# A change to a kernel

A Trainium2 kernel in raw Bass. Each change is traced through the code before it is run; then its result is given, and at the end why.

## The inputs

From the reference program:

~~~python
kernel_name = 'mk_conv_seq_d1_conv_nhwc768_r4_406329'
_drawn_inputs = setup_inputs
def setup_inputs(seed: int=0):
    np.random.seed(seed)
    _w = jnp.asarray
    def _rec_inputs():
        import jax
        import jax.numpy as jnp
        _gk = jax.random.key(seed)
        x = -0.0002221 + 1 * jax.random.normal(jax.random.fold_in(_gk, 1), (8, 16, 16, 192), jnp.float32)
        return x
    x = _rec_inputs()
    def _L0_conv_setup():
        import jax, jax.numpy as jnp
        import numpy as np
        B, H, W, C = (8, 16, 16, 192)
        HEADS = 12
        KD = C // HEADS
        WS = 14
        MLP_DIM = 768
        EPS = 1e-06
        def layer_norm(x, g, b):
            mu = jnp.mean(x, axis=-1, keepdims=True)
            var = jnp.var(x, axis=-1, keepdims=True)
            return (x - mu) * jax.lax.rsqrt(var + EPS) * g + b
        key = jax.random.key(seed)
        ks = jax.random.split(key, 10)
        s = 0.02
        return {'x': jax.random.normal(ks[0], (B, H, W, C), jnp.float32), 'ln1_g': jnp.ones((C,), jnp.float32), 'ln1_b': jnp.zeros((C,), jnp.float32), 'qkv_w': jax.random.normal(ks[1], (C, 3 * C), jnp.float32) * s, 'qkv_b': jnp.zeros((3 * C,), jnp.float32), 'proj_w': jax.random.normal(ks[2], (C, C), jnp.float32) * s, 'proj_b': jnp.zeros((C,), jnp.float32), 'rel_h': jax.random.normal(ks[3], (2 * WS - 1, KD), jnp.float32) * s, 'rel_w': jax.random.normal(ks[4], (2 * WS - 1, KD), jnp.float32) * s, 'ln2_g': jnp.ones((C,), jnp.float32), 'ln2_b': jnp.zeros((C,), jnp.float32), 'mlp_w1': jax.random.normal(ks[5], (C, MLP_DIM), jnp.float32) * s, 'mlp_b1': jnp.zeros((MLP_DIM,), jnp.float32), 'mlp_w2': jax.random.normal(ks[6], (MLP_DIM, C), jnp.float32) * s, 'mlp_b2': jnp.zeros((C,), jnp.float32)}
    _L0_conv_all = _L0_conv_setup()
    _L0_conv_in = {k: v for k, v in _L0_conv_all.items() if k in ('ln1_g', 'ln1_b', 'qkv_w', 'qkv_b', 'proj_w', 'proj_b', 'rel_h', 'rel_w', 'ln2_g', 'ln2_b', 'mlp_w1', 'mlp_b1', 'mlp_w2', 'mlp_b2')}
    del _L0_conv_all
    return {'x': x, 'L0_conv_ln1_g': _L0_conv_in['ln1_g'], 'L0_conv_ln1_b': _L0_conv_in['ln1_b'], 'L0_conv_qkv_w': _L0_conv_in['qkv_w'], 'L0_conv_qkv_b': _L0_conv_in['qkv_b'], 'L0_conv_proj_w': _L0_conv_in['proj_w'], 'L0_conv_proj_b': _L0_conv_in['proj_b'], 'L0_conv_rel_h': _L0_conv_in['rel_h'], 'L0_conv_rel_w': _L0_conv_in['rel_w'], 'L0_conv_ln2_g': _L0_conv_in['ln2_g'], 'L0_conv_ln2_b': _L0_conv_in['ln2_b'], 'L0_conv_mlp_w1': _L0_conv_in['mlp_w1'], 'L0_conv_mlp_b1': _L0_conv_in['mlp_b1'], 'L0_conv_mlp_w2': _L0_conv_in['mlp_w2'], 'L0_conv_mlp_b2': _L0_conv_in['mlp_b2']}
def setup_inputs(seed=0):
    import zlib
    import numpy as np
    out = dict(_drawn_inputs(seed))
    spreads = {'L0_conv_ln1_g': (1.0, 0.6),
     'L0_conv_ln1_b': (0.0, 0.8),
     'L0_conv_qkv_b': (0.0, 0.283),
     'L0_conv_proj_b': (0.0, 0.1),
     'L0_conv_ln2_g': (1.0, 0.6),
     'L0_conv_ln2_b': (0.0, 0.8),
     'L0_conv_mlp_b1': (0.0, 0.279),
     'L0_conv_mlp_b2': (0.0, 0.1)}
    factors = {'L0_conv_qkv_w': 6.735, 'L0_conv_rel_h': 8.0, 'L0_conv_rel_w': 8.0}
    for name, (base, spread) in spreads.items():
        noise = np.random.default_rng([zlib.crc32(name.encode()), seed]).standard_normal(out[name].shape)
        drawn = base * np.exp(spread * noise) if base else spread * noise
        out[name] = jnp.asarray(drawn.astype(out[name].dtype))
    for name, factor in factors.items():
        out[name] = (out[name] * factor).astype(out[name].dtype)
    return out
~~~

## The kernel

This version passes the check below. Parts that the changes do not touch are left out, as marked.

~~~python
from contextlib import ExitStack
import concourse.bass as bass
from concourse import mybir
F32 = mybir.dt.float32
F32R = mybir.dt.float32r
ACT = mybir.ActivationFunctionType
ALU = mybir.AluOpType
AX = mybir.AxisListType
B, H, W, C = 8, 16, 16, 192
HEADS = 12
KD = C // HEADS
WS = 14
MLP = 768
EPS = 1e-6
NIMG = H * W
T = B * NIMG
P = 128
NT = T // P
CHUNK = 512
NCH = T // CHUNK
WIN = WS * WS
HALF = WIN // 2
SIDE = WS * (W - WS)
REST = NIMG - WIN
MAIN = B * WIN
PAIR = 2 * REST
NP = B // 2
PADS = T
KCOLS = T + WIN
R_BIAS = 3 * KD
R_MASK = R_BIAS + 4 * WS
ROWS = P
R_MAX = ROWS - 2
MASKED = -1.0e30
A8 = 8
VD = KD + 1
QUAD = 2 * WIN + PAIR
RING = 3
LEAD = 3
def natural(ap, img0, n):
    return ap[:, img0 * NIMG:(img0 + n) * NIMG].rearrange("p (i h w) -> p i h w", i=n, h=H)
def images_of(group):
    first = 4 * (group % 2) + group // 2
    return first, first + 2
def rest(ap):
    return ap[:, MAIN:T].rearrange("p (i t) -> p i t", i=B)
def window_attention_block(nc, x, qkv_w, proj_w, mlp_w1, mlp_w2, vectors, rows, rel, kconst, qconst, selector,
# ... lines 48 to 50 left out
    with ExitStack() as ctx:
        base = -(-nc.sbuf_base // 32) * 32
        def room(at, *tensors):
            placed = []
            for name, shape, *dt in tensors:
                placed.append(nc.alloc_sbuf_tensor_at(name, shape, dt[0] if dt else F32, offset=at))
                n = 4
                for k in shape[1:]:
                    n *= k
                at += -(-n // 32) * 32
            assert at <= nc.sbuf_usable_end, (at, nc.sbuf_usable_end)
            return at, placed
        def sem(name):
            return ctx.enter_context(nc.semaphore(name))
        ps = ctx.enter_context(nc.psum_tensor("ps", [P, 8, 512], F32))
# ... lines 66 to 73 left out
            ("kop0", [ROWS, KCOLS], F32R), ("kop1", [ROWS, KCOLS], F32R))
        split, (hl0, hl1, hl2, bias8, bias4) = room(
            end, ("hl0", [P, 2, T]), ("hl1", [P, 2, KCOLS]), ("hl2", [P, 2, KCOLS]), ("bias8", [P, 2, 2, T]),
            ("bias4", [P, 2, T]))
        hl = (hl0, hl1, hl2)
        hi, lo = [a[:, 0] for a in hl], [a[:, 1] for a in hl]
        bias = (bias8[:, 0], bias8[:, 1], bias4)
        late, (xres, xn2, h2h, h2l, h2s, b1, gl, w10, w10h, w10l, w11, w11s, w11l, w2t, wp0, wp1, on0, rb,
               sel_in, sel) = room(
            end, ("xres", [P, NT, C]), ("xn2", [P, NT, C]), ("h2h", [P, 2, CHUNK], F32R), ("h2l", [P, 2, CHUNK], F32R),
            ("h2s", [P, 2, CHUNK], F32R), ("b1", [P, 6]), ("gl", [P, 2, 6, CHUNK]), ("w10", [P, MLP]),
            ("w10h", [P, MLP], F32R), ("w10l", [P, MLP], F32R),
            ("w11", [P, MLP]), ("w11s", [P, MLP], F32R), ("w11l", [C - P, MLP], F32R), ("w2t", [P, 6, C]),
            ("wp0", [P, C]), ("wp1", [C - P, C]), ("on0", [P, T]), ("rb", [P, 2, C]),
            ("sel_in", [2 * A8, 2, P]), ("sel", [2 * A8, 2, P], F32R))
        assert late <= split
        gl_at = end + 2 * 4 * NT * C + 3 * 8 * CHUNK + 32
        _, (ht0, ht1, xf0, xf2, xf1, wq0, wq1, relc, reld8, wpe0, wpe1, vb, reld4) = room(
            split, ("ht0", [P, T]), ("ht1", [C - P, T]), ("xf0", [P, T]), ("xf2", [P, T]),
            ("xf1", [P, T]), ("wq0", [P, 3 * C]), ("wq1", [C - P, 3 * C]), ("relc", [P, 2, 2 * WS - 1]),
            ("reld8", [P, 2, 2 * WS - 1, A8]), ("wpe0", [P, C]), ("wpe1", [C - P, C]), ("vb", [P, 2, P]),
            ("reld4", [P, 2, 2 * WS - 1, HEADS - A8]))
        den_parts = kst.rearrange("p (g l c) -> p g l c", g=4, l=2)
        xt = bias8[:, 0].rearrange("p l t -> p (l t)")[:, 0:NT * C].rearrange("p (t c) -> p t c", t=NT)
        htw = (bias4[:, 0], bias4[:, 1])
        _, (qop2, kop2, ppad, osb, prest, ot0, pm) = room(
            split, ("qop2", [ROWS, T], F32R), ("kop2", [ROWS, KCOLS], F32R), ("ppad", [P, 2, B * REST]),
            ("osb", [P, 2, QUAD]), ("prest", [PAIR, B * REST]), ("ot0", [P, T]), ("pm", [P, 4, 2, 2 * WIN]))
        _, (on1,) = room(split, ("on1", [C - P, T]))
        rd = nc.alloc_sbuf_tensor_at("rd", [2 * A8, 2, T], F32R, offset=gl_at)
        ot1 = nc.alloc_sbuf_tensor_at("ot1", [C - P, T], F32, offset=gl_at + 2 * 4 * T)
        qop, kop = (qop0, qop1, qop2), (kop0, kop1, kop2)
        xf = (xf0, xf1, xf2)
        s = {n: sem(n) for n in (
            "w_in", "rel_in", "x0_in", "x1_in", "x2_in", "x3_in", "kst_in", "bs_ready", "var_ready",
            "std_ready", "rstd_ready", "xn_ready", "tp_done", "ht0_ready", "ht1_ready", "proj_done", "xf_ready",
            "hi_ready", "lo_ready", "bias_done", "bhi_ready", "blo_ready", "v_done", "v_ready", "op_in",
            "op_in1", "op_in2", "s_done", "max_ready", "mt_done", "shift_ready", "shift_in", "shift_in1",
            "st_done", "exp_done", "pv_done", "osb_ready", "o_in", "o_in1", "late_in", "rden_ready", "bc_done",
            "on_ready", "pr_done", "pr8_done", "x2_ready", "st2_var", "st2_std", "st2_rstd", "xn2_ready",
            "tp2_done", "h2h_ready", "h2l_ready", "w1_split", "m1_done", "gl_ready", "m2_done", "y_ready",
            "y_out", "chain_dve", "xpb_ready", "parts_ready", "rest_shift_in", "rest_shift_in1", "last_out_in",
            "vec_in", "wpe_in", "vshift_ready", "vshift_done", "rest_hi_ready", "vb_ready", "rb_ready",
            "sel_ready", "b1_done", "b1_ready", "w1_high", "last_den_in", "hidden_in", "res_ready",
            "rd0_in", "rd1_in", "xb2_ready", "pads_ready", "c0_in", "c1_in", "c2_in", "reld_ready", "htw_ready",
            "xn_early", "v_zero", "p_zero", "low_in", "low_in1", "low_in2",
        )}
        op_in = [s["op_in"], s["op_in1"], s["op_in2"]]
        rest_shift_in = [s["rest_shift_in"], s["rest_shift_in1"]]
        low_in = [s["low_in"], s["low_in1"], s["low_in2"]]
        shift_in = [s["shift_in"], s["shift_in1"]]
        o_in = [s["o_in"], s["o_in1"]]
        const_in = [s["c0_in"], s["c1_in"], s["c2_in"]]
        x_in = [s["x0_in"], s["x1_in"], s["x2_in"], s["x3_in"]]
        G1A, B1A, G1B, B1B, G2A, B2A, G2B, B2B = range(8)
        BQKV = 8
        BM1 = 11
        SCL = 17
        BV = 20
        def place(h):
            if h < A8:
                return (0, KD * h), (1, KD * h)
            return (2, KD * (h - A8)), (2, 64 + KD * (h - A8))
# ... lines 137 to 141 left out
            def places(part):
                main = bias[min(kind, 2)][r0:r1, part]
                r = rest(main)
                main = main[:, 0:MAIN].rearrange("p (i h w) -> p i h w", i=B, h=WS)
                side = r[:, :, 0:SIDE].rearrange("p i (h w) -> p i h w", h=WS)
                low = r[:, :, SIDE:REST].rearrange("p i (h w) -> p i h w", w=W)
                if kind % 2 == 0:
                    main, side, low = (a.rearrange("p i h w -> p h i w") for a in (main, side, low))
                    return main[:, 4 * b:4 * b + n], side[:, 4 * b:4 * b + n], low
                main, side, low = (a.rearrange("p i h w -> p w i h") for a in (main, side, low))
                return main[:, 4 * b:4 * b + n], low[:, 4 * b:4 * b + 4], side
# ... lines 153 to 157 left out
        def score_bank(n):
            return (n + (n > 1) + (n > 9)) % 2
        REST_MAX_BANK, MAIN_MAX_BANK = 0, 1
        VALUE_BANKS = (2, 3, 6, 7)
        def spread_bank(j):
            return (1 + j) % 2
        def rest_views(tile_, src):
            o, n = rest(tile_), natural(src, 0, B)
            return ((o[:, :, 0:SIDE].rearrange("p i (h w) -> p i h w", h=WS), n[:, :, 0:WS, WS:W]),
                    (o[:, :, SIDE:REST].rearrange("p i (h w) -> p i h w", w=W), n[:, :, WS:H, :]))
        def output_rows(h):
            dst, r0 = (ot0, KD * h) if h < A8 else (ot1, KD * (h - A8))
            return [(den[32 * (h % 4):32 * (h % 4) + 32, h // 4], osb[KD:P:32, h % 2])] + [
                (dst[r0:r0 + KD, QUAD * j:QUAD * (j + 1)], osb[32 * j:32 * j + KD, h % 2]) for j in range(4)]
        def low_biases_loaded(h):
            return 32 * len(range(h, A8 - 1, -RING))
        def operands_loaded(h):
            return 16 * sum(5 if n < A8 else 6 for n in range(h % RING, h + 1, RING))
        N_LATE, N_HIDDEN = 6 * 16, 5 * 16
        block = ctx.enter_context(nc.Block())
        @block.sync
        def _(sp):
            def load_x(c):
                sp.dma_start(xt[:, 4 * c:4 * c + 4], x_tiles[:, 4 * c:4 * c + 4, :]).then_inc(x_in[c], 16)
            load_x(0)
            sp.dma_start(ident[:], ident_in).then_inc(s["vec_in"], 16)
            sp.dma_start(vec[:], vectors).then_inc(s["vec_in"], 16)
            load_x(1)
            for wt, r0, r1 in ((wq0, 0, P), (wq1, P, C)):
# ... lines 187 to 194 left out
            def lay_constants(slot):
                k, q = kop[slot].bitcast(F32), qop[slot].bitcast(F32)
                for dst, n, c0, w in ((0, B, 0, WIN), (MAIN, NP, WIN, PAIR), (PADS, 1, WIN + PAIR, WIN)):
                    sp.dma_start(k[R_BIAS:ROWS, dst:dst + n * w].rearrange("p (i t) -> p i t", i=n),
                                 kst[R_BIAS:ROWS, c0:c0 + w].unsqueeze(1).to_broadcast([ROWS - R_BIAS, n, w])
                                 ).then_inc(const_in[slot], 16)
                for dst, c0, w in ((0, 0, 2 * WIN), (MAIN, 2 * WIN, PAIR)):
                    sp.dma_start(q[R_MASK:ROWS, dst:dst + NP * w].rearrange("p (i t) -> p i t", i=NP),
                                 kst[0:ROWS - R_MASK, c0:c0 + w].unsqueeze(1).to_broadcast([ROWS - R_MASK, NP, w])
                                 ).then_inc(const_in[slot], 16)
# ... lines 205 to 235 left out
            lay_constants(1)
            sp.dma_start(wpe0[:], proj_w[0:P]).then_inc(s["wpe_in"], 16)
            sp.dma_start(wpe1[:], proj_w[P:C]).then_inc(s["wpe_in"], 16)
            load_operands(0)
            load_operands(1)
            sp.wait_ge(s["bias_done"], 8)
            sp.wait_ge(s["htw_ready"], 2 * NCH + 4)
            lay_constants(2)
            load_operands(2)
            sp.wait_ge(s["vshift_ready"], 1)
            for h in range(HEADS):
                if h and h + 2 < HEADS:
                    load_operands(h + 2)
                if h == HEADS - 3:
                    for n in range(HEADS - RING, HEADS):
                        sp.wait_ge(op_in[n % RING], operands_loaded(n))
                        sp.wait_ge(low_in[n % RING], low_biases_loaded(n))
                    for dst, src in ((sel_in[:], selector), (rb[:, 0], rows[0:1, :].to_broadcast([P, C])),
                                     (rb[:, 1], rows[1:2, :].to_broadcast([P, C])), (wp0[:], proj_w[0:P]),
                                     (xres[:, 0:NT // 2], x_tiles[:, 0:NT // 2]), (xres[:, NT // 2:NT], x_tiles[:, NT // 2:NT])):
                        sp.dma_start(dst, src).then_inc(s["late_in"], 16)
                if h == HEADS - 2:
                    sp.wait_ge(s["rden_ready"], 2)
                    for k in range(2):
                        for l in range(2):
                            sp.dma_start(rd[A8 * l + 4 * k:A8 * l + 4 * (k + 1), 0].bitcast(F32),
                                         den_parts[:, k, l]).then_inc(s["rd0_in"], 16)
                    for dst, src in ((wp1[:], proj_w[P:C]), (w10[:], mlp_w1[0:P]), (w11[0:C - P], mlp_w1[P:C]),
                                     (w11[C - P:P], mlp_w1[P:C]), (w2t[:], mlp_w2.rearrange("(m p) c -> p m c", p=P))):
                        sp.dma_start(dst, src).then_inc(s["hidden_in"], 16)
            sp.wait_ge(s["osb_ready"], 2 * HEADS)
            for n, (dst, src) in enumerate(output_rows(HEADS - 1)):
                sp.dma_start(dst, src).then_inc(s["last_out_in"] if n else s["last_den_in"], 16)
            sp.wait_ge(s["rden_ready"], 3)
            for l in range(2):
                sp.dma_start(rd[4 * l:4 * (l + 1), 1].bitcast(F32), den_parts[:, 2, l]).then_inc(s["rd1_in"], 16)
            for t in range(0, NT, 2):
                sp.wait_ge(s["y_ready"], t // 2 + 1)
                sp.dma_start(out_tiles[:, t:t + 2], xn2[:, t:t + 2]).then_inc(s["y_out"], 16)
            sp.wait_ge(s["y_out"], 16 * (NT // 2))
        @block.gpsimd
        def _(pool):
            g = nc.gpsimd
            def normalise(c):
                pool.wait_ge(x_in[c], 16)
                pool.wait_ge(s["rstd_ready"], c + 1)
                for k in range(4):
                    t = 4 * c + k
                    g.tensor_scalar(xt[:, 4 * c + k], xt[:, 4 * c + k], rstd[:, t:t + 1], nmr[:, t:t + 1],
                                    ALU.mult, ALU.add).then_inc(s["xn_ready"], 1)
            def split_lo(m, c):
                pool.wait_ge(s["hi_ready"], 3 * c + m + 1)
                n = slice(2 * c * WIN, 2 * (c + 1) * WIN)
                g.tensor_tensor(lo[m][:, n].rearrange("p (i h w) -> p i h w", i=2, h=WS).bitcast(F32R),
                                natural(xf[m], 2 * c, 2)[:, :, 0:WS, 0:WS],
                                hi[m][:, n].rearrange("p (i h w) -> p i h w", i=2, h=WS),
                                ALU.subtract).then_inc(s["lo_ready"], 1)
            def relative_tables():
                pool.wait_ge(s["rel_in"], 16 * A8)
                for d, nh in ((reld8, A8), (reld4, HEADS - A8)):
                    g.tensor_tensor(d[:].rearrange("p a r j -> p (a r) j"),
                                    relc[:].rearrange("p a r -> p (a r)").unsqueeze(2).to_broadcast([P, 2 * (2 * WS - 1), nh]),
                                    vec[:, 24:24 + nh].unsqueeze(1).to_broadcast([P, 2 * (2 * WS - 1), nh]),
                                    ALU.mult).then_inc(s["reld_ready"], 1)
            for n, a_ in enumerate((v_main, v_pad)):
                g.memset(a_[3 * P // 4:], 0.0).then_inc(s["v_zero"], 1)
                pool.wait_ge(s["v_zero"], n + 1)
            normalise(2)
            normalise(3)
            relative_tables()
            for c in range(NCH):
                for m in range(3):
                    split_lo(m, c)
            pool.wait_ge(s["bs_ready"], 1)
            def pads(m, n):
                b_ = bs[:, m:m + 1].to_broadcast([P, WIN])
                g.tensor_copy(hi[m][:, PADS:KCOLS].bitcast(F32R), b_).then_inc(s["pads_ready"], 1)
                pool.wait_ge(s["pads_ready"], 2 * n + 1)
                g.tensor_tensor(lo[m][:, PADS:KCOLS].bitcast(F32R), b_, hi[m][:, PADS:KCOLS],
                                ALU.subtract).then_inc(s["pads_ready"], 1)
            pads(1, 0)
            pads(2, 1)
            pool.wait_ge(s["bias_done"], 8)
            pool.wait_ge(s["lo_ready"], 18)
            pool.wait_ge(s["pads_ready"], 4)
            g.memset(ppad[3 * P // 4:], 0.0).then_inc(s["p_zero"], 1)
            pool.wait_ge(s["v_done"], 10)
            pool.wait_ge(s["vshift_done"], 1)
            pool.wait_ge(s["p_zero"], 1)
            g.memset(pm[3 * P // 4:], 0.0).then_inc(s["p_zero"], 1)
            pool.wait_ge(s["p_zero"], 2)
            def store_heads_output(h):
                pool.wait_ge(s["osb_ready"], 2 * (h + 1))
                for dst, src in output_rows(h):
                    pool.dma_start(dst, src).then_inc(o_in[h % 2], 16)
            def load_low_biases(h):
                n = HEADS - A8
                pool.wait_ge(s["st_done"], 6 * (h - RING + 1))
                pool.wait_ge(s["blo_ready"], 16)
                for a_ in range(2):
                    r0 = 64 * a_ + h - A8
                    pool.dma_start(qop[h % RING].bitcast(F32)[R_BIAS + 2 * a_ + 1:R_MASK:4],
                                   bias4[r0:r0 + n * (WS - 1) + 1:n, 1]).then_inc(low_in[h % RING], 16)
            for h in range(HEADS - 2):
                if A8 <= h + RING < HEADS:
                    load_low_biases(h + RING)
                store_heads_output(h)
            pool.wait_ge(s["late_in"], N_LATE)
            g.tensor_tensor(rb[:, 0], rb[:, 0], vshift[:], ALU.add).then_inc(s["rb_ready"], 1)
            pool.wait_ge(s["rb_ready"], 1)
            for c in range(NCH):
                g.tensor_tensor(xres[:, 4 * c:4 * c + 4], xres[:, 4 * c:4 * c + 4],
                                rb[:, 0:1].to_broadcast([P, 4, C]), ALU.add).then_inc(s["xpb_ready"], 1)
            store_heads_output(HEADS - 2)
            for t in range(NT):
                if t % 4 == 0:
                    pool.wait_ge(s["st2_rstd"], t // 4 + 1)
                g.tensor_scalar(xn2[:, t], xres[:, t], rstd[:, t:t + 1], nmr[:, t:t + 1],
                                ALU.mult, ALU.add).then_inc(s["xn2_ready"], 1)
                if t % 4 == 3:
                    c = t // 4
                    pool.wait_ge(s["xn2_ready"], t + 1)
                    g.tensor_tensor(xres[:, 4 * c:4 * c + 4], xres[:, 4 * c:4 * c + 4],
                                    rb[:, 1:2].to_broadcast([P, 4, C]), ALU.add).then_inc(s["xb2_ready"], 1)
        @block.scalar
        def _(act):
            a = nc.scalar
            def std_of(c):
                act.wait_ge(s["var_ready"], c + 1)
                a.activation(std[:, 4 * c:4 * c + 4], var[:, 4 * c:4 * c + 4], ACT.Sqrt).then_inc(s["std_ready"], 1)
            def channels0(c):
                act.wait_ge(s["tp_done"], 2 * c + 1)
                a.activation(ht0[:, c * CHUNK:(c + 1) * CHUNK], ps[:, c % 2, :], ACT.Identity,
                             scale=vec[:, G1A:G1A + 1], bias=vec[:, B1A:B1A + 1]).then_inc(s["ht0_ready"], 1)
            def unit(m, c):
                u = 3 * c + m
                act.wait_ge(s["proj_done"], u + 1)
                a.activation(xf[m][:, c * CHUNK:(c + 1) * CHUNK], ps[:, 4 + u % 4, :], ACT.Identity,
                             scale=vec[:, SCL + m:SCL + m + 1], bias=bs[:, m:m + 1]).then_inc(s["xf_ready"], 1)
            act.wait_ge(s["vec_in"], 2 * 16)
            std_of(0)
# ... lines 377 to 390 left out
            def bias_hi(v):
                act.wait_ge(s["bias_done"], v + 1)
                for src, high, _ in bias_views(v):
                    o = a.copy(high.bitcast(F32R), src)
                o.then_inc(s["bhi_ready"], 1)
            for v in range(8):
                bias_hi(v)
            for u in range(10):
                act.wait_ge(s["v_done"], u + 1)
                if u == 0:
                    act.wait_ge(s["v_zero"], 2)
                n = HALF if u < 8 else PAIR
                src = ps[0:n, VALUE_BANKS[u % 4], 0:2 * C].rearrange("p (k h d) -> p k h d", k=2, h=HEADS)
# ... lines 404 to 411 left out
            def main_shifts(h):
                act.wait_ge(s["mt_done"], 2 * h + 1)
                if h >= 2:
                    act.wait_ge(shift_in[h % 2], 16 * (h // 2))
                a.copy(shift[:, h % 2].bitcast(F32R), ps[0:4 * B, MAIN_MAX_BANK, 0:HALF]).then_inc(s["shift_ready"], 1)
                act.wait_ge(s["shift_ready"], 2 * h + 1)
                act.dma_start(qop[h % RING].bitcast(F32)[R_MAX:ROWS, 0:MAIN], shift[:, h % 2]).then_inc(shift_in[h % 2], 16)
            def rest_shifts(h):
                act.wait_ge(s["mt_done"], 2 * h + 2)
                if h >= 2:
                    act.wait_ge(rest_shift_in[h % 2], 16 * (h // 2))
                a.copy(shift_rest[:, h % 2].bitcast(F32R), ps[0:2 * NP, REST_MAX_BANK, 0:PAIR]).then_inc(s["shift_ready"], 1)
                act.wait_ge(s["shift_ready"], 2 * h + 2)
                act.dma_start(qop[h % RING].bitcast(F32)[R_MAX:ROWS, MAIN:T], shift_rest[:, h % 2]).then_inc(rest_shift_in[h % 2], 16)
            def exp_group(h, gi):
                n = 6 * h + gi
                if n == 0:
                    act.wait_ge(s["p_zero"], 2)
                act.wait_ge(s["st_done"], n + 1)
                if h == 0 and gi == 0:
                    act.wait_ge(s["blo_ready"], 16)
                b0 = 2 + 2 * (n % 2)
                if gi < 4:
                    if h:
                        act.wait_ge(s["pv_done"], 4 * (h - 1) + gi // 2 + 1)
                    a.activation(pm[0:HALF, gi], ps[0:HALF, b0:b0 + 2, 0:2 * WIN], ACT.Exp).then_inc(s["exp_done"], 1)
                elif gi == 4:
                    if h:
                        act.wait_ge(s["pv_done"], 4 * h)
                    a.activation(ppad[0:HALF], ps[0:HALF, b0:b0 + 2, 0:B * REST], ACT.Exp).then_inc(s["exp_done"], 1)
                else:
                    a.activation(prest[:], ps[0:PAIR, b0, 0:B * REST], ACT.Exp).then_inc(s["exp_done"], 1)
            def main_output(h):
                if h >= 2:
                    act.wait_ge(o_in[h % 2], 5 * 16 * (h // 2))
                act.wait_ge(s["pv_done"], 4 * h + 2)
                a.copy(osb[:, h % 2, 0:2 * WIN], ps[:, 6, 0:2 * WIN]).then_inc(s["osb_ready"], 1)
            def rest_output(h):
                act.wait_ge(s["pv_done"], 4 * h + 4)
                a.copy(osb[:, h % 2, 2 * WIN:QUAD], ps[:, 7, 0:PAIR]).then_inc(s["osb_ready"], 1)
            main_shifts(0)
            for v in range(12, 16):
                bias_hi(v)
            rest_shifts(0)
            def hidden_weights_high():
                act.wait_ge(s["hidden_in"], N_HIDDEN)
                a.activation(w10h[:], w10[:], ACT.Identity, scale=vec[:, G2A:G2A + 1]).then_inc(s["w1_high"], 1)
                a.activation(w11s[:], w11[:], ACT.Identity, scale=vec[:, G2B:G2B + 1]).then_inc(s["w1_high"], 1)
            for h in range(HEADS):
# ... lines 461 to 472 left out
            def second_std(k):
                n = slice(4 * k, 4 * (k + 1))
                act.wait_ge(s["st2_var"], k + 1)
                a.activation(std[:, n], var[:, n], ACT.Sqrt).then_inc(s["st2_std"], 1)
            def second_channels(c):
                if c >= 2:
                    act.wait_ge(s["m1_done"], 6 * (c - 1))
                act.wait_ge(s["tp2_done"], 2 * c + 1)
                a.copy(h2h[:, c % 2], ps[:, 6 + c % 2, :]).then_inc(s["h2h_ready"], 1)
                act.wait_ge(s["tp2_done"], 2 * c + 2)
                a.copy(h2s[0:C - P, c % 2], ps[0:C - P, c % 2, :]).then_inc(s["h2h_ready"], 1)
# ... lines 484 to 499 left out
        def _(dve):
            v_ = nc.vector
            n_chain = [0]
            def after(ins):
                n_chain[0] += 1
                ins.then_inc(s["chain_dve"], 1)
                dve.wait_ge(s["chain_dve"], n_chain[0])
            def stats_of(src, tiles):
                for t in tiles:
                    o = v_.bn_stats(stats[:, t], src(t))
                after(o)
                for t in tiles:
                    o = v_.bn_aggr(mv[:, t], stats[:, t])
                after(o)
            def rstd_of(t0, t1):
                after(v_.reciprocal(rstd[:, t0:t1], std[:, t0:t1]))
                return v_.scalar_tensor_tensor(nmr[:, t0:t1], mv[:, t0:t1, 0], -1.0, rstd[:, t0:t1], ALU.mult, ALU.mult)
# ... lines 517 to 524 left out
            def early_stats(c):
                dve.wait_ge(x_in[c], 16)
                stats_of(lambda t: xt[:, t], range(4 * c, 4 * c + 4))
                v_.tensor_scalar(var[:, 4 * c:4 * c + 4], mv[:, 4 * c:4 * c + 4, 1], EPS, None,
                                 ALU.add).then_inc(s["var_ready"], 1)
            def early_rstd(c):
                dve.wait_ge(s["std_ready"], c + 1)
                rstd_of(4 * c, 4 * c + 4).then_inc(s["rstd_ready"], 1)
            def channels1(c):
                dve.wait_ge(s["tp_done"], 2 * c + 2)
                v_.tensor_scalar(ht1[:, c * CHUNK:(c + 1) * CHUNK], ps[0:64, 2 + c % 2, :], vec[0:64, G1B:G1B + 1],
                                 vec[0:64, B1B:B1B + 1], ALU.mult, ALU.add).then_inc(s["ht1_ready"], 1)
            def split_hi(m, c):
                dve.wait_ge(s["xf_ready"], 3 * c + m + 1)
                v_.tensor_copy(hi[m][:, 2 * c * WIN:2 * (c + 1) * WIN].rearrange("p (i h w) -> p i h w", i=2, h=WS).bitcast(F32R),
                               natural(xf[m], 2 * c, 2)[:, :, 0:WS, 0:WS]).then_inc(s["hi_ready"], 1)
            def window_order(c):
                dve.wait_ge(s["ht0_ready"], c + 1)
                dve.wait_ge(s["ht1_ready"], c + 1)
                for kc, (ht, r) in enumerate(((ht0, P), (ht1, C - P))):
                    v_.tensor_copy(htw[kc][0:r, 2 * c * WIN:2 * (c + 1) * WIN].rearrange("p (i h w) -> p i h w", i=2, h=WS),
                                   natural(ht, 2 * c, 2)[:, :, 0:WS, 0:WS]).then_inc(s["htw_ready"], 1)
                if c == NCH - 1:
                    for kc, (ht, r) in enumerate(((ht0, P), (ht1, C - P))):
                        for o, i in rest_views(htw[kc][0:r], ht):
                            v_.tensor_copy(o, i).then_inc(s["htw_ready"], 1)
            def normalise_early(c):
                dve.wait_ge(s["rstd_ready"], c + 1)
                for t in range(4 * c, 4 * c + 4):
                    v_.tensor_scalar(xt[:, t], xt[:, t], rstd[:, t:t + 1], nmr[:, t:t + 1],
                                     ALU.mult, ALU.add).then_inc(s["xn_early"], 1)
            early_stats(0)
            early_stats(1)
# ... lines 558 to 578 left out
            v_.tensor_copy(vb[:, 0], vec[:, BV:BV + 1].to_broadcast([P, P]))
            v_.tensor_copy(vb[:, 1], vec[:, BV + 1:BV + 2].to_broadcast([P, P])).then_inc(s["vb_ready"], 1)
            def bias_lo(v):
                dve.wait_ge(s["bhi_ready"], v + 1)
                if v == 8:
                    dve.wait_ge(s["v_done"], 10)
                for src, high, low in bias_views(v):
                    o = v_.tensor_tensor(low.bitcast(F32R), src, high, ALU.subtract)
                o.then_inc(s["blo_ready"], 1)
            for v in range(8):
                bias_lo(v)
            def maxima(h, n):
# ... lines 591 to 594 left out
                if n < B:
                    v_.tensor_reduce(nmax[0:HALF, h % 2, 2 * n:2 * n + 2],
                                     ps[0:HALF, bank, 0:2 * WIN].rearrange("p (t k) -> p t k", t=2),
                                     AX.X, ALU.max, negate=True).then_inc(s["max_ready"], 1)
                else:
                    p_ = 2 * B + n - B
                    v_.tensor_reduce(nmax[:, h % 2, p_:p_ + 1], ps[0:PAIR, bank, 0:PAIR + WIN],
                                     AX.X, ALU.max, negate=True).then_inc(s["max_ready"], 1)
            def maxima_parts(high, low, m, n_done):
                dve.wait_ge(s["max_ready"], n_done)
                after(v_.tensor_copy(high.bitcast(F32R), m))
                v_.tensor_tensor(low.bitcast(F32R), m, high, ALU.subtract).then_inc(s["parts_ready"], 1)
            def reciprocal_parts(k):
                after(v_.reciprocal(den[:, k], den[:, k]))
                high, low = den_parts[:, k, 0], den_parts[:, k, 1]
                after(v_.tensor_copy(high.bitcast(F32R), den[:, k]))
                v_.tensor_tensor(low.bitcast(F32R), den[:, k], high, ALU.subtract).then_inc(s["rden_ready"], 1)
# ... lines 612 to 631 left out
            def tokens_of(ap, j):
                n = natural(ap, 2 * j, 2)
                return n[:, :, 0:WS, 0:WS], n[:, :, 0:WS, WS:W], n[:, :, WS:H, :]
            def in_quadrant(ap):
                r = ap[:, 2 * WIN:QUAD].rearrange("p (i t) -> p i t", i=2)
                return (ap[:, 0:2 * WIN].rearrange("p (i h w) -> p i h w", i=2, h=WS),
                        r[:, :, 0:SIDE].rearrange("p i (h w) -> p i h w", h=WS),
                        r[:, :, SIDE:REST].rearrange("p i (h w) -> p i h w", w=W))
            def normalise(k, j):
                dst, src, n = ((on0, ot0, P), (on1, ot1, C - P))[k]
                dve.wait_ge(s["bc_done"], 4 * k + j + 1)
                for d, x1, x2 in zip(tokens_of(dst[0:n], j), in_quadrant(src[0:n, QUAD * j:QUAD * (j + 1)]),
                                     in_quadrant(ps[0:n, spread_bank(j), :])):
                    o = v_.tensor_tensor(d, x1, x2, ALU.mult)
                o.then_inc(s["on_ready"], 1)
            def residual_of_eight(u):
                dve.wait_ge(s["pr8_done"], u + 1)
                dve.wait_ge(s["xpb_ready"], u // 2 + 1)
                v_.tensor_tensor(xres[:, 2 * u:2 * u + 2], ps[:, u % 2, 0:2 * C].rearrange("p (k c) -> p k c", k=2),
                                 xres[:, 2 * u:2 * u + 2], ALU.add).then_inc(s["res_ready"], 1)
            dve.wait_ge(s["late_in"], N_LATE)
            v_.tensor_copy(sel[:], sel_in[:]).then_inc(s["sel_ready"], 1)
            for j in range(4):
                normalise(0, j)
            dve.wait_ge(s["w1_high"], 2)
            v_.scalar_tensor_tensor(w10l[:], w10[:], vec[:, G2A:G2A + 1], w10h[:], ALU.mult,
                                    ALU.subtract).then_inc(s["w1_split"], 1)
            v_.scalar_tensor_tensor(w11l[:], w11[0:C - P], vec[0:C - P, G2B:G2B + 1], w11s[0:C - P], ALU.mult,
                                    ALU.subtract).then_inc(s["w1_split"], 1)
            for u in range(NT // 2):
                residual_of_eight(u)
                if u == 5:
                    dve.wait_ge(o_in[0], 5 * 16 * HEADS // 2)
                    dve.wait_ge(o_in[1], 5 * 16 * (HEADS // 2 - 1))
                    dve.wait_ge(s["last_den_in"], 16)
                    reciprocal_parts(2)
            dve.wait_ge(s["b1_done"], 1)
            v_.tensor_tensor(b1[:], ps[:, 2, 0:6], vec[:, BM1:BM1 + 6], ALU.add).then_inc(s["b1_ready"], 1)
            dve.wait_ge(s["last_out_in"], 4 * 16)
            def residual(c):
# ... lines 672 to 686 left out
            def second_rstd(c):
                dve.wait_ge(s["st2_std"], c + 1)
                rstd_of(4 * c, 4 * (c + 1)).then_inc(s["st2_rstd"], 1)
# ... lines 690 to 697 left out
            def second_channels_lo(c):
                dve.wait_ge(s["h2h_ready"], 2 * c + 2)
                if c >= 2:
                    dve.wait_ge(s["m1_done"], 6 * (c - 1))
                v_.tensor_tensor(h2l[:, c % 2], ps[:, 6 + c % 2, :], h2h[:, c % 2], ALU.subtract).then_inc(s["h2l_ready"], 1)
                v_.tensor_tensor(h2s[C - P:P, c % 2], ps[0:C - P, c % 2, :], h2s[0:C - P, c % 2],
                                 ALU.subtract).then_inc(s["h2l_ready"], 1)
            def results(c):
                for u in (2 * c, 2 * c + 1):
                    dve.wait_ge(s["m2_done"], u + 1)
                    dve.wait_ge(s["xb2_ready"], c + 1)
                    v_.tensor_tensor(xn2[:, 2 * u:2 * u + 2], ps[:, 4 + u % 2, 0:2 * C].rearrange("p (k c) -> p k c", k=2),
                                     xres[:, 2 * u:2 * u + 2], ALU.add).then_inc(s["y_ready"], 1)
# ... lines 711 to 722 left out
        def _(pe):
            mm = nc.tensor.matmul
            pe.wait_ge(s["vec_in"], 2 * 16)
            def transposes(c, src, done, banks, evac, n):
                if c >= 2:
                    for e in evac:
                        pe.wait_ge(e, n * (c - 1))
                for k in range(4):
                    o = nc.tensor.transpose(ps[:, banks[0] + c % 2, P * k:P * (k + 1)], src(c, k)[:, 0:P], ident[:])
                o.then_inc(done, 1)
                for k in range(4):
                    o = nc.tensor.transpose(ps[0:64, banks[1] + c % 2, P * k:P * (k + 1)], src(c, k)[:, P:C], ident[:])
                o.then_inc(done, 1)
            def project(c):
                cols = slice(c * CHUNK, (c + 1) * CHUNK)
                pe.wait_ge(s["w_in"], 8 * 16)
                pe.wait_ge(s["ht0_ready"], c + 1)
                pe.wait_ge(s["ht1_ready"], c + 1)
                for m in range(3):
                    u = 3 * c + m
                    if u >= 4:
                        pe.wait_ge(s["xf_ready"], u - 3)
                    for k, (wt, ht) in enumerate(((wq0, ht0), (wq1, ht1))):
                        o = mm(ps[:, 4 + u % 4, :], wt[:, P * m:P * (m + 1)], ht[:, cols], start=(k == 0), stop=(k == 1))
                    o.then_inc(s["proj_done"], 1)
            def early_src(c, k):
                return xt[:, 4 * c + k]
            for c in range(NCH):
                if c < 2:
                    pe.wait_ge(s["xn_early"], 4 * (c + 1))
                else:
                    pe.wait_ge(s["xn_ready"], 4 * (c - 1))
# ... lines 755 to 796 left out
            def values_bias():
                pe.wait_ge(s["wpe_in"], 32)
                pe.wait_ge(s["vb_ready"], 1)
                pe.wait_ge(s["v_ready"], 9)
                mm(ps[:, 2, 0:C], vb[:, 0], wpe0[:], start=True, stop=False)
                mm(ps[:, 2, 0:C], vb[0:C - P, 1], wpe1[:], start=False, stop=True).then_inc(s["vshift_done"], 1)
            for u in range(4):
                values(u)
            def score_piece(h, n):
                k, bank = 12 * h + n, score_bank(n)
                q, kk = qop[h % RING], kop[h % RING]
                if n == 0:
                    pe.wait_ge(op_in[h % RING], operands_loaded(h))
                    if h >= A8:
                        pe.wait_ge(low_in[h % RING], low_biases_loaded(h))
                    pe.wait_ge(const_in[h % RING], 5 * 16)
                if n in (2, 10):
# ... lines 814 to 831 left out
            def main_max_rows(h):
                pe.wait_ge(s["max_ready"], 12 * h + 9)
                pe.wait_ge(s["parts_ready"], 2 * h + 1)
                nc.tensor.transpose(ps[0:4 * B, MAIN_MAX_BANK, 0:HALF], parts[:, h % 2, :],
                                    ident[0:HALF, 0:HALF]).then_inc(s["mt_done"], 1)
            def rest_max_rows(h):
                pe.wait_ge(s["parts_ready"], 2 * h + 2)
                if h + 1 < HEADS:
                    pe.wait_ge(s["max_ready"], 12 * (h + 1) + 1)
                nc.tensor.transpose(ps[0:2 * NP, REST_MAX_BANK, 0:PAIR], parts_rest[:, h % 2, :],
                                    ident[0:PAIR, 0:PAIR]).then_inc(s["mt_done"], 1)
            def weights(h, gi):
                n = 6 * h + gi
# ... lines 845 to 870 left out
            def sums(h, gi):
# ... lines 872 to 888 left out
                else:
                    for p_ in range(NP):
                        o = mm(ps[32 * p_:32 * p_ + VD, 7, 0:PAIR], v_rest[:, p_, h, :],
                               prest[:, PAIR * p_:PAIR * (p_ + 1)], start=False, stop=True)
                o.then_inc(s["pv_done"], 1)
            def spread(k, j):
                n, heads = ((P, A8), (C - P, HEADS - A8))[k]
# ... lines 896 to 901 left out
                    pe.wait_ge(s["on_ready"], j - 1)
                elif k and j < 2:
                    pe.wait_ge(s["res_ready"], NT // 2)
                elif k:
                    pe.wait_ge(s["on_ready"], 4 + j - 1)
                mm(ps[0:n, spread_bank(j), :], sel[0:2 * heads, k, 0:n], rd[0:2 * heads, k, QUAD * j:QUAD * (j + 1)],
                   start=True, stop=True).then_inc(s["bc_done"], 1)
            def shift_of_hidden():
                pe.wait_ge(s["hidden_in"], N_HIDDEN)
                pe.wait_ge(s["exp_done"], 6 * HEADS)
                for m in range(6):
                    mm(ps[:, 2, m:m + 1], w10[:, P * m:P * (m + 1)], vec[:, B2A:B2A + 1], start=True, stop=False)
                    o = mm(ps[:, 2, m:m + 1], w11[0:C - P, P * m:P * (m + 1)], vec[0:C - P, B2B:B2B + 1], start=False, stop=True)
                o.then_inc(s["b1_done"], 1)
            def projection_of_eight(u):
                pe.wait_ge(s["on_ready"], 4)
                if u >= 2:
                    pe.wait_ge(s["res_ready"], u - 1)
                for k in range(2):
                    t = 2 * u + k
                    o = mm(ps[:, u % 2, C * k:C * (k + 1)], on0[:, P * t:P * (t + 1)], wp0[:], start=True, stop=True)
                o.then_inc(s["pr8_done"], 1)
            def scores_for_maxima(g):
                h, n = g // 12 + 1, g % 12
                if n == 10 and h < HEADS:
                    main_max_rows(h)
                if n == 2 and h <= HEADS:
                    rest_max_rows(h - 1)
                if h < HEADS:
                    score_piece(h, n)
# ... lines 932 to 958 left out
                        elif gi == 4:
                            projection_of_eight(0)
                        else:
                            projection_of_eight(1)
            sums(HEADS - 1, 5)
            for u in range(2, NT // 2):
                projection_of_eight(u)
            shift_of_hidden()
            def projection(c):
                for u in (2 * c, 2 * c + 1):
                    if u == 0:
                        pe.wait_ge(s["b1_ready"], 1)
                    if u >= 4:
                        pe.wait_ge(s["x2_ready"], u - 3)
                    pe.wait_ge(s["on_ready"], 4 + c + 1)
                    for k in range(2):
                        t = 2 * u + k
                        o = mm(ps[:, 2 + u % 4, C * k:C * (k + 1)], on1[:, P * t:P * (t + 1)], wp1[:], start=True, stop=True)
                    o.then_inc(s["pr_done"], 1)
            spread(1, 0)
            spread(1, 1)
            projection(0)
            spread(1, 2)
            projection(1)
            spread(1, 3)
            projection(2)
            def late_src(c, k):
                return xn2[:, 4 * c + k]
            def second_transposes(c):
                if c == 0:
                    pe.wait_ge(s["osb_ready"], 2 * HEADS)
                    pe.wait_ge(s["on_ready"], 8)
                pe.wait_ge(s["xn2_ready"], 4 * (c + 1))
                transposes(c, late_src, s["tp2_done"], (6, 0), (s["h2h_ready"], s["h2l_ready"]), 2)
            def hidden(c):
                pe.wait_ge(s["h2h_ready"], 2 * (c + 1))
                pe.wait_ge(s["h2l_ready"], 2 * (c + 1))
                for m in range(6):
                    n = 6 * c + m
                    if n == 0:
                        pe.wait_ge(s["w1_split"], 2)
                        pe.wait_ge(s["x2_ready"], 6)
                    if n >= 2:
                        pe.wait_ge(s["gl_ready"], n - 1)
                    terms = ((w10h, h2h[:, c % 2]), (w10l, h2h[:, c % 2]), (w10h, h2l[:, c % 2]),
                             (w11s, h2s[:, c % 2]), (w11l, h2s[0:C - P, c % 2]))
                    for i, (wt, ht) in enumerate(terms):
                        o = mm(ps[:, 2 + n % 2, :], wt[:, P * m:P * (m + 1)], ht, start=(i == 0), stop=(i == 4))
                    o.then_inc(s["m1_done"], 1)
                    if m == 1 and c + 1 < NCH:
                        second_transposes(c + 1)
            def second_layer(c):
                pe.wait_ge(s["gl_ready"], 6 * (c + 1))
                for u in (2 * c, 2 * c + 1):
                    if u == 0:
                        pe.wait_ge(s["x2_ready"], NT // 2)
                    if u >= 2:
                        pe.wait_ge(s["y_ready"], u - 1)
# ... lines 1017 to 1053 left out
    for n, (_, _, cls) in enumerate(cols[WIN:WIN + PAIR]):
        q[R_MASK + cls, 2 * WIN + n] = 1.0
    return k[R_BIAS:], q[R_MASK:]
def kernel(**inputs):
# ... lines 1058 to 1093 left out
    args = {n: nc.dram_tensor(f"in_{n}", a.shape, _mybir.dt.from_np(a.dtype), kind="ExternalInput").ap()
            for n, a in arrays.items()}
    args["out"] = nc.dram_tensor("out_0", (B, H, W, C), _mybir.dt.float32, kind="ExternalOutput").ap()
# ... lines 1097 to 1100 left out
~~~

## The check

Each version is built for the chip and then run in the instruction-level simulator with its race detector on. The run must end, and the outputs must be finite and agree with the reference within bounds. A version can fail by a data race, a semaphore race, a deadlock, NaN or inf, wrong values, a read of memory that it has not written, or a refusal by the build. The simulator fills memory that was never written with NaN and refuses most reads of bytes that still belong to an earlier tile. The race detector takes semaphore waits and drains, with what follows from them, as order. Queue order serves between TensorE's matmuls and transposes, except in the row-tile case below; on another engine it does not order a compute instruction's write after an earlier compute instruction's read, whatever the distance. It also counts as data races, when nothing orders them, two engines on one PSUM bank and 32-partition quadrant, reads included; two matmuls from different row tiles of one tiling mode into one bank and quadrant; and two Pool instructions in which different Q7 cores both read or both write the same 16 partitions, the cores being counted from each operand's start partition. A wait on an engine's compute instruction covers its earlier compute instructions. Most reads of SBUF or PSUM bytes last written under another tensor's name are refused, padding included.

## Change 1, to the kernel above

~~~diff
--- before.py
+++ after.py
@@ -83,8 +83,8 @@
             end, ("xres", [P, NT, C]), ("xn2", [P, NT, C]), ("h2h", [P, 2, CHUNK], F32R), ("h2l", [P, 2, CHUNK], F32R),
             ("h2s", [P, 2, CHUNK], F32R), ("b1", [P, 6]), ("gl", [P, 2, 6, CHUNK]), ("w10", [P, MLP]),
             ("w10h", [P, MLP], F32R), ("w10l", [P, MLP], F32R),
-            ("w11", [P, MLP]), ("w11s", [P, MLP], F32R), ("w11l", [C - P, MLP], F32R), ("w2t", [P, 6, C]),
-            ("wp0", [P, C]), ("wp1", [C - P, C]), ("on0", [P, T]), ("rb", [P, 2, C]),
+            ("w11", [P, MLP]), ("w11s", [P, MLP], F32R), ("w11l", [P, MLP], F32R), ("w2t", [P, 6, C]),
+            ("wp0", [P, C]), ("wp1", [P, C]), ("on0", [P, T]), ("rb", [P, 2, C]),
             ("sel_in", [2 * A8, 2, P]), ("sel", [2 * A8, 2, P], F32R))
         assert late <= split
         gl_at = end + 2 * 4 * NT * C + 3 * 8 * CHUNK + 32
@@ -96,10 +96,11 @@
         den_parts = kst.rearrange("p (g l c) -> p g l c", g=4, l=2)
         xt = bias8[:, 0].rearrange("p l t -> p (l t)")[:, 0:NT * C].rearrange("p (t c) -> p t c", t=NT)
         htw = (bias4[:, 0], bias4[:, 1])
-        _, (qop2, kop2, ppad, osb, prest, ot0, pm) = room(
+        pm_at, (qop2, kop2, ppad, osb, prest, ot0) = room(
             split, ("qop2", [ROWS, T], F32R), ("kop2", [ROWS, KCOLS], F32R), ("ppad", [P, 2, B * REST]),
-            ("osb", [P, 2, QUAD]), ("prest", [PAIR, B * REST]), ("ot0", [P, T]), ("pm", [P, 4, 2, 2 * WIN]))
-        _, (on1,) = room(split, ("on1", [C - P, T]))
+            ("osb", [P, 2, QUAD]), ("prest", [PAIR, B * REST]), ("ot0", [P, T]))
+        _, (pm,) = room(pm_at, ("pm", [P, 4, 2, 2 * WIN]))
+        _, (on1,) = room(pm_at, ("on1", [P, T]))
         rd = nc.alloc_sbuf_tensor_at("rd", [2 * A8, 2, T], F32R, offset=gl_at)
         ot1 = nc.alloc_sbuf_tensor_at("ot1", [C - P, T], F32, offset=gl_at + 2 * 4 * T)
         qop, kop = (qop0, qop1, qop2), (kop0, kop1, kop2)
@@ -116,7 +117,7 @@
             "vec_in", "wpe_in", "vshift_ready", "vshift_done", "rest_hi_ready", "vb_ready", "rb_ready",
             "sel_ready", "b1_done", "b1_ready", "w1_high", "last_den_in", "hidden_in", "res_ready",
             "rd0_in", "rd1_in", "xb2_ready", "pads_ready", "c0_in", "c1_in", "c2_in", "reld_ready", "htw_ready",
-            "xn_early", "v_zero", "p_zero", "low_in", "low_in1", "low_in2",
+            "xn_early", "v_zero", "p_zero", "wp_zero", "low_in", "low_in1", "low_in2",
         )}
         op_in = [s["op_in"], s["op_in1"], s["op_in2"]]
         rest_shift_in = [s["rest_shift_in"], s["rest_shift_in1"]]
@@ -260,7 +261,7 @@
                         for l in range(2):
                             sp.dma_start(rd[A8 * l + 4 * k:A8 * l + 4 * (k + 1), 0].bitcast(F32),
                                          den_parts[:, k, l]).then_inc(s["rd0_in"], 16)
-                    for dst, src in ((wp1[:], proj_w[P:C]), (w10[:], mlp_w1[0:P]), (w11[0:C - P], mlp_w1[P:C]),
+                    for dst, src in ((wp1[0:C - P], proj_w[P:C]), (w10[:], mlp_w1[0:P]), (w11[0:C - P], mlp_w1[P:C]),
                                      (w11[C - P:P], mlp_w1[P:C]), (w2t[:], mlp_w2.rearrange("(m p) c -> p m c", p=P))):
                         sp.dma_start(dst, src).then_inc(s["hidden_in"], 16)
             sp.wait_ge(s["osb_ready"], 2 * HEADS)
@@ -341,12 +342,18 @@
                     load_low_biases(h + RING)
                 store_heads_output(h)
             pool.wait_ge(s["late_in"], N_LATE)
+            g.memset(wp1[C - P:P], 0.0).then_inc(s["wp_zero"], 1)
+            pool.wait_ge(s["wp_zero"], 1)
             g.tensor_tensor(rb[:, 0], rb[:, 0], vshift[:], ALU.add).then_inc(s["rb_ready"], 1)
             pool.wait_ge(s["rb_ready"], 1)
             for c in range(NCH):
                 g.tensor_tensor(xres[:, 4 * c:4 * c + 4], xres[:, 4 * c:4 * c + 4],
                                 rb[:, 0:1].to_broadcast([P, 4, C]), ALU.add).then_inc(s["xpb_ready"], 1)
             store_heads_output(HEADS - 2)
+            pool.wait_ge(s["xpb_ready"], NCH)
+            pool.wait_ge(s["pv_done"], 4 * HEADS - 2)
+            g.memset(on1[C - P:P], 0.0).then_inc(s["wp_zero"], 1)
+            pool.wait_ge(s["wp_zero"], 2)
             for t in range(NT):
                 if t % 4 == 0:
                     pool.wait_ge(s["st2_rstd"], t // 4 + 1)
@@ -656,7 +663,7 @@
             dve.wait_ge(s["w1_high"], 2)
             v_.scalar_tensor_tensor(w10l[:], w10[:], vec[:, G2A:G2A + 1], w10h[:], ALU.mult,
                                     ALU.subtract).then_inc(s["w1_split"], 1)
-            v_.scalar_tensor_tensor(w11l[:], w11[0:C - P], vec[0:C - P, G2B:G2B + 1], w11s[0:C - P], ALU.mult,
+            v_.scalar_tensor_tensor(w11l[:], w11[:], vec[:, G2B:G2B + 1], w11s[:], ALU.mult,
                                     ALU.subtract).then_inc(s["w1_split"], 1)
             for u in range(NT // 2):
                 residual_of_eight(u)
@@ -911,7 +918,7 @@
                 pe.wait_ge(s["exp_done"], 6 * HEADS)
                 for m in range(6):
                     mm(ps[:, 2, m:m + 1], w10[:, P * m:P * (m + 1)], vec[:, B2A:B2A + 1], start=True, stop=False)
-                    o = mm(ps[:, 2, m:m + 1], w11[0:C - P, P * m:P * (m + 1)], vec[0:C - P, B2B:B2B + 1], start=False, stop=True)
+                    o = mm(ps[:, 2, m:m + 1], w11[:, P * m:P * (m + 1)], vec[:, B2B:B2B + 1], start=False, stop=True)
                 o.then_inc(s["b1_done"], 1)
             def projection_of_eight(u):
                 pe.wait_ge(s["on_ready"], 4)
@@ -968,6 +975,7 @@
                 for u in (2 * c, 2 * c + 1):
                     if u == 0:
                         pe.wait_ge(s["b1_ready"], 1)
+                        pe.wait_ge(s["wp_zero"], 2)
                     if u >= 4:
                         pe.wait_ge(s["x2_ready"], u - 3)
                     pe.wait_ge(s["on_ready"], 4 + c + 1)
@@ -1001,7 +1009,7 @@
                     if n >= 2:
                         pe.wait_ge(s["gl_ready"], n - 1)
                     terms = ((w10h, h2h[:, c % 2]), (w10l, h2h[:, c % 2]), (w10h, h2l[:, c % 2]),
-                             (w11s, h2s[:, c % 2]), (w11l, h2s[0:C - P, c % 2]))
+                             (w11s, h2s[:, c % 2]), (w11l, h2s[:, c % 2]))
                     for i, (wt, ht) in enumerate(terms):
                         o = mm(ps[:, 2 + n % 2, :], wt[:, P * m:P * (m + 1)], ht, start=(i == 0), stop=(i == 4))
                     o.then_inc(s["m1_done"], 1)
~~~

### Trace

1. Hunks in order.
 - `w11l`, `wp1` and `on1` become 128 partitions tall. `on1` moves from `split` to `pm_at`, where `pm` lies.
 - One new semaphore, `wp_zero`.
 - The `wp1` load now targets `wp1[0:C - P]`.
 - Pool gains `memset(wp1[C - P:P])` with a wait at 1, then waits on `xpb_ready` and `pv_done`, then `memset(on1[C - P:P])` with a wait at 2.
 - DVE computes `w11l` over 128 rows.
 - PE uses full `w11` with full `vec[:, B2B:B2B + 1]`, waits on `wp_zero` 2 in `projection`, and uses full `h2s` with `w11l`.

2. Space. `room` counts only `shape[1:]`, so taller tensors shift nothing. `late` sums to 97824 bytes over `end`: `wp1` sits at 85280 to 86048, `w11l` at 76832 to 79904. `split` is at 16384+17952+17952+32768+16384 = 101440. The assert holds. `pm_at` is split + 8192 + 8992 + 3840 + 4096 + 1920 + 8192 = split + 35232. `pm` takes 4\*2\*392\*4 = 12544 bytes and `on1` takes 8192, so `on1` ends inside `pm`'s range. The top of the layout does not move.

3. Are bytes under `wp1[64:128]` still wanted when Pool clears them? `bias4` starts at 85056, so `wp1` covers bytes 224 to 992 of `bias4[:, 0]`, whose rows from 64 up belong to heads 8 to 11. Pool first passes `late_in` at `N_LATE` = 96. SP issues those six loads only after `op_in[n % RING]` at `operands_loaded(n)` and `low_in` at `low_biases_loaded(n)` for n = 9, 10, 11. Slot 2 at head 11 counts head 8 too. Every operand load out of the bias tensors has therefore landed. `load_operands` is left out, but its count is what SP waits on. Nothing touches these bytes later except `wp1` itself.

4. Does the memset meet the `wp1` DMA? The DMA writes rows 0 to 63, the memset 64 to 127. They are disjoint, and both write under the name `wp1`. PE reads all 128 rows: `shift_of_hidden` has already waited for `hidden_in` 80, and `projection(0)` waits for `wp_zero` 2.

5. Pool cores. A memset that starts at partition 64 has core 0 on 64 to 79, while a full operand gives those to core 4. The Trainium skill says consecutive Pool instructions are no barrier between cores. First memset: its predecessor on the compute path is the `pm` memset, followed by `wait_ge(s["p_zero"], 2)`; its successor follows `wait_ge(s["wp_zero"], 1)`. Second memset: the four `xpb_ready` additions precede it, and `pool.wait_ge(s["xpb_ready"], NCH)` = 4 covers them; `wait_ge(s["wp_zero"], 2)` stands before the first `xn2` write. Both sides of both instructions are fenced.

6. Can `on1[64:128]` be cleared while `pm` is in use? `exp_group` for gi 0..3 waits for `4 * (h - 1) + gi // 2 + 1` before overwriting `pm`, so a head's `pv_done` counts 1 and 2 release groups 0,1 and 2,3. For head 11 the last main sum raises it to 44+2 = 46, and `4 * HEADS - 2` is 46. ACT writes to `pm` precede the PE reads through `exp_done`. `main_output` uses the same count, 4h+2, for the finished main part. The body of `sums` is partly left out, but these consumers agree on the count. The clear is ordered.

7. Lower half: DVE writes `on1[0:64]` in `normalise(1, j)` after `bc_done` 5+j. `spread(1, j)` is issued after `sums(HEADS - 1, 5)`, and matmuls complete in program order, so all `pm` reads precede it. The Pool memset occupies other partitions. `pm` has no later user, so the move off `qop2` costs nothing.

8. Is every column of `on1` written before `projection`? The upper half is memset whole. In the lower half, `tokens_of` covers images 2j and 2j+1, 512 columns, with `on_ready` 4+c+1 for c = 0, 1, 2 and the last. For t = 4c..4c+3 the columns are 512c to 512c+511. The product adds 0\*0 for 64 rows: finite and harmless.

9. Could the new waits lock? Pool needs `osb_ready` 22, its own `xpb_ready` 4 and `pv_done` 46. The `xpb_ready` increments DVE needs for `residual_of_eight` are issued before the new `pv_done` wait. PE reaches 46 before `projection(0)`, which is where it waits on Pool. The later `st2_rstd` waits follow the memset. No cycle appears. `wp_zero` has one incrementing engine, with its two increments separated by a wait, so each threshold has one meaning.

10. `w11l` on 128 rows. `w11[C - P:P]` is loaded with a second copy of `mlp_w1[P:C]`, and `w11s` is already made on all rows with `scale=vec[:, G2B:G2B + 1]`. `h2s[C - P:P]` holds the low part of h2, so the passing term `w11s` times `h2s` gives high times (high + low), which needs `G2B` repeated in rows 64 up. The new rows of `w11l` are then the low part of the same weights. The new term adds low times low, a tiny correct contribution. The three DVE operands all start at partition 0, `w1_high` 2 orders `w11s`, and that wait follows `hidden_in`. Old `bias8` bytes under the new rows are released through `late_in`. `hidden` waits for `w1_split` 2 and both `h2l_ready` increments.

11. `shift_of_hidden`, new rows: the sum gains `mlp_w1[P:C]` transposed times `vec[64:128, B2B]`. Are those vector entries zero? If ln2_b were repeated there as ln2_g is in `G2B`, the second channel block's shift would be doubled, visibly, since ln2_b has spread 0.8. The vector construction is in the left-out lines of `kernel`. No printed line reads rows 64 up of `B2B`, `B1B` or the value-bias tail as data: `channels1` slices `vec[0:64, B1B:B1B + 1]`, and the old code sliced `B2B`. Only `G2B` had a need for repetition. Zero padding fits, but it is unproved. The bytes themselves are loaded by `sp.dma_start(vec[:], vectors)`, and `G2B` rows were read whole, so never-written memory is not the concern.

12. Matmul legality: K = 128 with a moving operand from partition 0 on both sides. `w11l` and `h2s` are both F32R, `wp1` and `on1` both F32. Replacing 64-row products by full-row ones introduces no new row tile or bank.

13. Weighing. Synchronisation, overlays and initialisation all close. The riskiest new access is the `on1[C - P:P]` memset over `pm`, closed by `pool.wait_ge(s["pv_done"], 4 * HEADS - 2)`. The remaining exposure is the unseen `B2B` padding, which would give wrong values. The printed lines point to a pass.

Verdict before the run: it passes the check (chance of passing: 77 in 100).

### Result

The version passed the check. It also gave the right result on a Trainium2 chip.

## Why change 1 passed

A near version read memory that it had not written, or went out of bounds:

~~~text
RuntimeError: Attempt to read data for sbuf tensor on1_118 (id: 75) accessed memory that's potentially conflicting with
  - pm_117 (line 56, 
~~~

From that version to this one:

~~~diff
--- before.py
+++ after.py
@@ -351,4 +351,8 @@
                                 rb[:, 0:1].to_broadcast([P, 4, C]), ALU.add).then_inc(s["xpb_ready"], 1)
             store_heads_output(HEADS - 2)
+            pool.wait_ge(s["xpb_ready"], NCH)
+            pool.wait_ge(s["pv_done"], 4 * HEADS - 2)
+            g.memset(on1[C - P:P], 0.0).then_inc(s["wp_zero"], 1)
+            pool.wait_ge(s["wp_zero"], 2)
             for t in range(NT):
                 if t % 4 == 0:
@@ -972,5 +976,5 @@
                     if u == 0:
                         pe.wait_ge(s["b1_ready"], 1)
-                        pe.wait_ge(s["wp_zero"], 1)
+                        pe.wait_ge(s["wp_zero"], 2)
                     if u >= 4:
                         pe.wait_ge(s["x2_ready"], u - 3)
~~~

`projection` reads `on1[:, P * t:P * (t + 1)]` on all 128 partitions, but `normalise(1, j)` writes only `on1[0:64]`. The change makes `on1` [P, T] and lays it at `pm_at`, over `pm`, so rows 64 to 127 hold `pm` bytes until something writes them as `on1`. That something is `g.memset(on1[C - P:P], 0.0)`, and `pe.wait_ge(s["wp_zero"], 2)` orders PE's first read after it.

The near version has neither the memset nor the second count; PE waits for 1, which only the `wp1` memset gives. Its message names a read of `on1_118` conflicting with `pm_117`. The reading instruction is not in the printed message; likely it is the `projection` matmul. The deciding rule is the check's: most reads of bytes last written under another tensor's name are refused. Zero rows in `wp1` do not excuse the read. On a chip those bytes would be old exponentials in rows 64 to 97 and the zeros of the `pm` memset from row 98 up, all times zero; that version on a chip is not run.

The memset itself could have overtaken `pm`'s users. `pool.wait_ge(s["pv_done"], 4 * HEADS - 2)`, a wait for 46, holds it behind the last main sums, and `pool.wait_ge(s["xpb_ready"], NCH)` fences it from Pool's earlier additions, whose Q7 cores divide the partitions differently.

The trace in hindsight. The forecast was right. Step 6 decided it, with step 8 showing that every `on1` row is written under its own name. Step 11 has a false statement: "No printed line reads rows 64 up of `B2B`, `B1B` or the value-bias tail as data". `v_.tensor_copy(vb[:, 1], vec[:, BV + 1:BV + 2].to_broadcast([P, P]))` reads all 128 rows of that tail, though the matmul then uses only `vb[0:C - P, 1]`. Step 11's forecast of zero padding in `B2B` was a guess on left-out lines of `kernel`; the right result on the simulator and the chip makes it very likely. Step 6 rested partly on the left-out body of `sums`; the pass with the race detector on agrees with its count of 46.

To carry over. When a matmul operand is widened to 128 partitions over an overlaid buffer, check that every added row is written under the new tensor's name after the old tensor's last use, and that the reader waits for that write even if the other operand is zero there.
